# A change to a kernel

A Trainium2 kernel in Tile. Each change is traced through the code before it is run; then its result is given, and at the end why.

## The inputs

From the reference program:

~~~python
kernel_name = 'mk_adj_ffn_d1_adj_512_3b07e3'
def setup_inputs(seed: int = 0):
    np.random.seed(seed)
    _w = jnp.asarray
    def _rec_inputs():
        import jax
        import jax.numpy as jnp
        _gk = jax.random.key(seed)
        x = -0.0005207 + 1.001 * jax.random.normal(jax.random.fold_in(_gk, 1), (4096, 512), jnp.float32)
        _w = (1.0 + jnp.arange(4096, dtype=jnp.float32)) ** -0.5
        _w = _w / _w.mean()
        _pij = jnp.clip(0.00390625 * _w[:, None] * _w[None, :], 0.0, 1.0)
        _a = jax.random.uniform(jax.random.fold_in(_gk, 2), (4096, 4096)) < _pij
        _af = _a.astype(jnp.float32)
        adj = _af
        return x, adj
    x, adj = _rec_inputs()
    def _L0_gnn_setup():
        import jax, jax.numpy as jnp
        import numpy as np
        N = 4096
        INPUT_DIM = 512
        KEY_DIM = 64
        OUT_DIM = 512
        N_HEADS = 8
        IDENTITY_BIAS = 0.01
        MASK_VAL = 1e+16
        def _xavier(key, shape, gain=np.sqrt(2.0)):
            std = gain * np.sqrt(2.0 / (shape[-2] + shape[-1]))
            return jax.random.normal(key, shape, dtype=jnp.float32) * np.float32(std)
        key = jax.random.key(seed)
        kx, ka, kk, kq, kv, ko = jax.random.split(key, 6)
        node_matrix = jax.random.normal(kx, (N, INPUT_DIM), dtype=jnp.float32)
        adjacency_matrix = jax.random.bernoulli(ka, 0.01, (N, N)).astype(jnp.float32)
        Wks = _xavier(kk, (N_HEADS, INPUT_DIM, KEY_DIM))
        Wqs = _xavier(kq, (N_HEADS, INPUT_DIM, KEY_DIM))
        Wvs = _xavier(kv, (N_HEADS, INPUT_DIM, KEY_DIM))
        Wo = _xavier(ko, (N_HEADS, KEY_DIM, OUT_DIM))
        return {'node_matrix': node_matrix, 'adjacency_matrix': adjacency_matrix, 'Wks': Wks, 'Wqs': Wqs, 'Wvs': Wvs, 'Wo': Wo}
    _L0_gnn_all = _L0_gnn_setup()
    _L0_gnn_in = {k: v for k, v in _L0_gnn_all.items() if k in ('Wks', 'Wqs', 'Wvs', 'Wo', )}
    del _L0_gnn_all
    def _L0_ffn_setup():
        import jax, jax.numpy as jnp
        import numpy as np
        B, T, D = (4, 2048, 512)
        E, H, K = (8, 512, 2)
        key = jax.random.key(seed)
        ks = jax.random.split(key, 8)
        s_in = 1.0 / np.sqrt(D)
        s_h = 1.0 / np.sqrt(H)
        return {'x': jax.random.normal(ks[0], (B, T, D), dtype=jnp.float32), 'Wg': jax.random.uniform(ks[1], (D, E), jnp.float32, -s_in, s_in), 'bg': jax.random.uniform(ks[2], (E,), jnp.float32, -s_in, s_in), 'W1': jax.random.uniform(ks[3], (E, D, H), jnp.float32, -s_in, s_in), 'b1': jax.random.uniform(ks[4], (E, H), jnp.float32, -s_in, s_in), 'W2': jax.random.uniform(ks[5], (E, H, H), jnp.float32, -s_h, s_h), 'b2': jax.random.uniform(ks[6], (E, H), jnp.float32, -s_h, s_h)}
    _L0_ffn_all = _L0_ffn_setup()
    _L0_ffn_in = {k: v for k, v in _L0_ffn_all.items() if k in ('Wg', 'bg', 'W1', 'b1', 'W2', 'b2', )}
    del _L0_ffn_all
    return {
        "x": x,
        "adj": adj,
        "L0_gnn_Wks": _L0_gnn_in["Wks"],
        "L0_gnn_Wqs": _L0_gnn_in["Wqs"],
        "L0_gnn_Wvs": _L0_gnn_in["Wvs"],
        "L0_gnn_Wo": _L0_gnn_in["Wo"],
        "L0_ffn_Wg": _L0_ffn_in["Wg"],
        "L0_ffn_bg": _L0_ffn_in["bg"],
        "L0_ffn_W1": _L0_ffn_in["W1"],
        "L0_ffn_b1": _L0_ffn_in["b1"],
        "L0_ffn_W2": _L0_ffn_in["W2"],
        "L0_ffn_b2": _L0_ffn_in["b2"],
    }
~~~

## The kernel

This version passes the check below. Parts that the changes do not touch are left out, as marked.

~~~python
from contextlib import ExitStack
import concourse.bass as bass
import concourse.tile as tile
from concourse import mybir
from concourse.bass import ts
from concourse.masks import make_identity
from concourse._compat import with_exitstack
F32 = mybir.dt.float32
BF16 = mybir.dt.bfloat16
I32 = mybir.dt.int32
U16 = mybir.dt.uint16
AF = mybir.ActivationFunctionType
ALU = mybir.AluOpType
AX = mybir.AxisListType
PSUM = bass.MemoryType.PSUM
DRAM = bass.MemoryType.DRAM
P = 128
# ... lines 18 to 21 left out
ROOM = [
# ... lines 23 to 45 left out
):
    nc = tc.nc
    dram = ctx.enter_context(tc.tile_pool(name="dram", bufs=1, space=DRAM))
    flag_d = dram.tile([1, 1], I32, name="flag_d")
    fast(tc, dram, flag_d, x, adj, Wks, Wqs, Wvs, Wo, Wg, bg, W1, b1, W2, b2, out)
    with tc.tile_pool(name="flag", bufs=1) as fp:
# ... lines 52 to 62 left out
def _fast(ctx, tc, dram, flag_d, x, adj, Wks, Wqs, Wvs, Wo, Wg, bg, W1, b1, W2, b2, out):
    nc = tc.nc
    N, D = x.shape
    H, _, KD = Wks.shape
    E, _, HID = W1.shape
    DC = D // P
    HC = HID // P
    NT = N // P
    TB = 512
    TPB = TB // P
    NP = H * KD // P
    HD = H * KD
    NW = P // 16
    GL = 4
# ... lines 77 to 79 left out
    HALF = P // 2
    R = N + P
    NB = (2 * N + E * (P - 1)) // P
    W = D + 4
    ctx.enter_context(tc.manual_schedule())
    kv_d = dram.tile([N + 1, KVW], I32, name="kv_d")
    q_d = dram.tile([P, NP, N], F32, name="q_d")
    xs_d = dram.tile([E * R + P, W], F32, name="xs_d")
    const = ctx.enter_context(tc.tile_pool(name="const", bufs=1))
# ... lines 89 to 107 left out
    for i in range(NT):
        idx.append(const.tile([P, sum(ROOM[i])], I32, name=f"idx{i}"))
# ... lines 110 to 118 left out
    before = const.tile([P, E, E], F32, name="before")
# ... lines 120 to 126 left out
    def queue_lists(i, ohp, rp, psp, ptag):
        T = sum(ROOM[i])
        hold = {}
        def rows():
# ... lines 131 to 141 left out
            hold["ps"] = psp.tile([P, 2, T], F32, tag=ptag, name=f"pidx_{i}")
# ... lines 143 to 160 left out
        step = 8
# ... lines 162 to 165 left out
    def places(g, ind, lp, psp, ptag):
# ... lines 167 to 186 left out
        rank = lp.tile([P, GL, 3, NT], F32, tag="rank", name=f"rank_{g}")
# ... lines 188 to 204 left out
        place = lp.tile([P, GL, NT], F32, tag="place", name=f"place_{g}")
# ... lines 206 to 238 left out
    with ExitStack() as s1:
# ... lines 240 to 249 left out
        lp = s1.enter_context(tc.tile_pool(name="places", bufs=1))
# ... lines 251 to 264 left out
        work = s1.enter_context(tc.tile_pool(name="p1", bufs=2))
        block = s1.enter_context(tc.tile_pool(name="p1b", bufs=1))
        ps_t = s1.enter_context(tc.tile_pool(name="ps1t", bufs=1, space=PSUM))
        ps_m = s1.enter_context(tc.tile_pool(name="ps1m", bufs=3, space=PSUM))
# ... lines 269 to 329 left out
                xTs[b] = block.tile([P, DC, TB], F32, tag="xT", bufs=2, name=f"xT_{b}")
# ... lines 331 to 348 left out
        def keep_masks(i, pwd):
# ... lines 350 to 363 left out
            if i == NT // 2 - 1 or i == NT - 1:
                h0 = 0 if i < NT // 2 else NT // 2
# ... lines 366 to 372 left out
        LEAD = 4
        upto = [0] + [min(NT, -(-(i + 1) * NT // (NT - LEAD))) for i in range(NT)]
# ... lines 375 to 377 left out
        for i in range(NT):
# ... lines 379 to 381 left out
            while loaded < min(NT, upto[i + 1] + 2):
# ... lines 383 to 391 left out
            got = [(k, masks(k)) for k in range(upto[i], upto[i + 1])]
            run_jobs(4)
            for k, pwd in got:
                keep_masks(k, pwd)
            xT = xTs[b]
            pk = ps_m.tile([P, HD], F32, tag="mm", name=f"pk_{i}")
            pv = ps_m.tile([P, HD], F32, tag="mm", name=f"pv_{i}")
            for c in range(DC):
                nc.tensor.matmul(
                    pk, xT[:, c, ts(t, P)], w["k"][:, c, :], start=(c == 0), stop=(c == DC - 1)
                )
            for c in range(DC):
                nc.tensor.matmul(
                    pv, xT[:, c, ts(t, P)], w["v"][:, c, :], start=(c == 0), stop=(c == DC - 1)
# ... lines 406 to 408 left out
            kvr = work.tile([P, 2 * HD], F32, tag="kvr", name=f"kvr_{i}")
            nc.scalar.copy(kvr[:, :HD], pk)
            nc.vector.tensor_copy(kvr[:, HD:], pv)
            nc.sync.dma_start(out=kv_d[1 + i * P : 1 + (i + 1) * P, : 2 * HD], in_=kvr.bitcast(I32))
            run_jobs(3)
            if t == TPB - 1:
                qT = block.tile([P, NP, TB], F32, tag="qT", name=f"qT_{b}")
                for p in range(NP):
                    pq = ps_m.tile([P, TB], F32, tag="mm", name=f"pq_{b}_{p}")
                    for c in range(DC):
                        nc.tensor.matmul(
                            pq, w["q"][:, c, ts(p, P)], xT[:, c, :],
                            start=(c == 0), stop=(c == DC - 1),
                        )
                    nc.scalar.mul(qT[:, p, :], pq, KD ** -0.5)
                nc.sync.dma_start(out=q_d[:, :, ts(b, TB)], in_=qT)
        run_jobs(len(list_jobs))
    tail = ctx.enter_context(tc.tile_pool(name="tail", bufs=1))
    wff = ctx.enter_context(tc.tile_pool(name="wff", bufs=1))
    w1 = wff.tile([P, E, DC, HID], F32, name="w1")
    xs_ = {}
# ... lines 430 to 450 stand in the diff
            a_ = [("a", k) for k in range(ta)]
            b_ = [("b", ta + tm + k) for k in range(tb)]
            while a_ or b_:
                if a_:
                    order.append(a_.pop(0))
# ... lines 456 to 478 stand in the diff
        def gather(s):
            st = steps[s]
            g = kvp.tile([P, KVW], I32, tag="kv", name=f"kv_{s}")
            i = st["i"]
            if st["kind"] == "own":
                nc.sync.dma_start(
                    out=g[:, : 2 * HD], in_=kv_d[1 + i * P : 1 + (i + 1) * P, : 2 * HD]
                )
            else:
                nc.gpsimd.indirect_dma_start(
                    out=g, out_offset=None, in_=kv_d,
                    in_offset=bass.IndirectOffsetOnAxis(
                        ap=idx[i][:, st["at"] : st["at"] + 1], axis=0
                    ),
# ... lines 493 to 503 stand in the diff
            g, i = st["kv"], st["i"]
            pk = ps_k.tile([P, NP, P], F32, tag="k", name=f"pkT_{s}")
            for p in range(NP):
                nc.tensor.transpose(pk[:, p, :], g[:, ts(p, P)], ident)
            kT = step.tile([P, NP, P], F32, tag="kT", name=f"kT_{s}")
            nc.scalar.copy(kT, pk)
            st["kT"] = kT
            if st["kind"] == "own":
                wv, bv = own_words[:, i, :], bits
            else:
                wv = st["wv"][:, i * NW : (i + 1) * NW]
                bv = bits
                if st["kind"] == "a":
                    wv, bv = wv[:, : NW // 2], bits[:, : NW // 2]
                elif st["kind"] == "b":
                    wv, bv = wv[:, NW // 2 :], bits[:, NW // 2 :]
            nw = bv.shape[1]
            t = step.tile([P, NW, 16], U16, tag="t", bufs=4, name=f"t_{s}")
            nc.vector.tensor_tensor(
                t[:, :nw], wv.unsqueeze(2).to_broadcast([P, nw, 16]), bv, op=ALU.bitwise_and
            )
            st["t"] = t[:, :nw].rearrange("p w k -> p (w k)")
            if st["kind"] == "own":
                m = step.tile([P, P], F32, tag="m", bufs=2, name=f"m_{s}")
                nc.vector.scalar_tensor_tensor(
                    m, st["t"], 0.0, eye, op0=ALU.is_gt, op1=ALU.add
# ... lines 530 to 563 stand in the diff
                nc.vector.scalar_tensor_tensor(
# ... lines 565 to 606 stand in the diff
            [NT - 4, NT - 3], [NT - 2], [NT - 1]
        ]
        group_of = {i: g for g, m in enumerate(groups) for i in m}
        gst = {}
        def end_of(i, n):
            hold = {}
            def copy_o():
                o = mid.tile([P, NP, P], F32, tag="osb", name=f"osb_{i}")
                nc.scalar.copy(o, os_[i])
                hold["o"] = o
            def flip(k):
                pt = ps_m.tile([P, 4, P], F32, tag="m", name=f"paT_{i}_{k}")
                for h in range(4):
                    nc.tensor.transpose(pt[:, h, :], accs[i][:, 4 * k + h, :], ident)
                nc.vector.tensor_reduce(
                    sums[:, i, 4 * k : 4 * k + 4], pt, axis=AX.X, op=ALU.add
                )
            def spread():
# ... lines 625 to 631 stand in the diff
                for p in range(NP):
                    nc.tensor.transpose(pr[:, p, :], hold["rb"][:, ts(p, P)], ident)
                on = mid.tile([P, NP, P], F32, tag="on", name=f"on_{i}")
                nc.vector.tensor_mul(on, hold["o"], pr)
                hold["on"] = on
            def project(c):
                if c == 0:
                    hold["py"] = ps_m.tile([P, D], F32, tag="m", name=f"py_{i}")
                nc.tensor.matmul(
                    hold["py"], hold["on"][:, c, :], wo[:, c, :],
                    start=(c == 0), stop=(c == NP - 1),
                )
            def residual():
                g = group_of[i]
                m = groups[g]
                xi = xs_[i][:, :D]
                nc.vector.tensor_add(xi, xi, hold["py"])
                nc.sync.dma_start(out=out[ts(i, P), :], in_=xi)
                if g not in gst:
                    gst[g] = small.tile([P, 2, 4], F32, tag="mvg", name=f"mvg_{g}")
                k = m.index(i)
# ... lines 653 to 669 stand in the diff
            hold = {}
            def root():
                mv = gst[g]
                var = small.tile([P, 4], F32, tag="var", name=f"var_{g}")
                nc.vector.tensor_scalar_add(var[:, :G], mv[:, 1, :G], EPS)
                half = small.tile([P, 4], I32, tag="half", name=f"half_{g}")
                nc.vector.tensor_single_scalar(
                    half[:, :G], var[:, :G].bitcast(I32), 1, op=ALU.logical_shift_right
                )
                y = small.tile([P, 4], F32, tag="root", name=f"root_{g}")
                nc.vector.tensor_scalar(
                    y[:, :G].bitcast(I32), half[:, :G], -1.0, float(RSQRT_MAGIC),
                    op0=ALU.mult, op1=ALU.add,
                )
                nc.vector.tensor_scalar_mul(var[:, :G], var[:, :G], -0.5)
                for k in range(3):
                    t = small.tile([P, 4], F32, tag="rt", name=f"rt_{g}_{k}")
                    nc.vector.tensor_mul(t[:, :G], y[:, :G], y[:, :G])
                    nc.vector.tensor_mul(t[:, :G], t[:, :G], var[:, :G])
                    nc.vector.scalar_tensor_tensor(
                        y[:, :G], t[:, :G], 1.5, y[:, :G], op0=ALU.add, op1=ALU.mult
                    )
                hold["y"] = y
                hold["l"] = small.tile([P, 4, E], F32, tag="l", name=f"l_{g}")
            def norm(k):
                xi = xs_[m[k]]
                nc.vector.tensor_scalar(
                    xi[:, :D], xi[:, :D], gst[g][:, 0, k : k + 1], hold["y"][:, k : k + 1],
                    op0=ALU.subtract, op1=ALU.mult,
                )
                nc.gpsimd.iota(xi[:, D : D + 1].bitcast(I32), pattern=[[0, 1]],
                               base=m[k] * P, channel_multiplier=1)
            def flip(k):
                i = m[k]
                pt = ps_m.tile([P, DC, P], F32, tag="m", name=f"px_{i}")
                for c in range(DC):
                    nc.tensor.transpose(pt[:, c, :], xs_[i][:, ts(c, P)], ident)
                xT = mid.tile([P, DC, P], F32, tag="x2T", name=f"x2T_{i}")
                nc.scalar.copy(xT, pt)
                hold["xT", k] = xT
            def gate(k):
                i = m[k]
                pl = ps_m.tile([P, E], F32, tag="m", name=f"pl_{i}")
                for c in range(DC):
                    nc.tensor.matmul(
                        pl, hold["xT", k][:, c, :], wg[:, c, :],
                        start=(c == 0), stop=(c == DC - 1),
# ... lines 717 to 737 stand in the diff
                nc.vector.tensor_single_scalar(chosen[:, :G], r, 2.0, op=ALU.is_lt)
                upto = small_tile("upto", [5, E], BF16)
                nc.vector.tensor_copy(upto[:, 0], count)
# ... lines 741 to 772 stand in the diff
                nc.vector.reciprocal(w2_[:, 0, :G], more[:, :G])
                nc.vector.tensor_mul(w2_[:, 1, :G], less[:, :G], w2_[:, 0, :G])
                nc.vector.tensor_sub(w2_[:, 0, :G], w2_[:, 0, :G], w2_[:, 1, :G])
                for k in range(G):
                    xi = xs_[m[k]]
                    nc.vector.tensor_copy(xi[:, D + 1 : D + 2], slot[:, 0, k : k + 1])
                    nc.vector.tensor_copy(xi[:, D + 2 : D + 4], w2_[:, :, k])
            def scatter(k, j):
                nc.gpsimd.memset(tick, 0.0)
                s = nc.gpsimd.indirect_dma_start(
                    out=xs_d,
                    out_offset=bass.IndirectOffsetOnAxis(
                        ap=hold["slot"][:, j, k : k + 1], axis=0
                    ),
                    in_=xs_[m[k]], in_offset=None,
                )
                for t in scatters:
                    tc.declare_no_dep(s.ins, t.ins, reason="other rows")
                scatters.append(s)
            at(n, root)
# ... lines 793 to 806 stand in the diff
                    n += 1
        AHEAD = 8
        tick = small.tile([1, 1], F32, bufs=1, name="tick")
        wo = mid.tile([P, NP, D], F32, name="wo")
        nc.scalar.dma_start(
            out=wo, in_=Wo.rearrange("h k o -> (h k) o").rearrange("(c p) o -> p c o", p=P)
# ... lines 813 to 819 stand in the diff
            while issued < min(upto, S):
                st = steps[issued]
                if st["k"] == 0:
                    if st["i"] == 0:
                        load_q(0)
                    if st["i"] + 1 < NT:
                        load_q(st["i"] + 1)
                gather(issued)
                issued += 1
# ... lines 829 to 835 stand in the diff
        turn_upto(3)
# ... lines 837 to 856 stand in the diff
                for e in range(E):
                    nc.scalar.dma_start(
                        out=w2[:, e], in_=W2[e].rearrange("(c p) f -> p c f", p=P)
                    )
            n += 1
        pn = ps_m.tile([P, E], F32, tag="m", name="pn")
        nc.tensor.matmul(pn, ones, count, start=True, stop=True)
        number = tail.tile([P, E], F32, name="number")
        nc.vector.tensor_copy(number, pn)
        fl = tail.tile([P, NT, H], F32, name="fl")
        nc.vector.tensor_single_scalar(fl, sums, SUM_MIN, op=ALU.is_ge)
        nc.vector.scalar_tensor_tensor(
# ... lines 869 to 871 left out
        nc.vector.tensor_reduce(
            fine[:, 0:1], fl.rearrange("p t h -> p (t h)"), axis=AX.X, op=ALU.min
        )
        nc.vector.tensor_reduce(fine[:, 1:2], over, axis=AX.X, op=ALU.max)
# ... lines 876 to 880 left out
        bad_i = tail.tile([1, 1], I32, name="bad_i")
        nc.vector.tensor_single_scalar(bad_i, pb[:1], 0.5, op=ALU.is_gt)
        nc.sync.dma_start(out=flag_d, in_=bad_i)
        full = tail.tile([P, NT], F32, name="full")
        nc.gpsimd.iota(full, pattern=[[P, NT]], base=0, channel_multiplier=0,
                       allow_small_or_imprecise_dtypes=True)
        more = tail.tile([P, E, NT], F32, name="more")
        nc.vector.tensor_tensor(
            more, number.unsqueeze(2).to_broadcast([P, E, NT]),
            full.unsqueeze(1).to_broadcast([P, E, NT]), op=ALU.is_gt,
        )
        tiles_e = tail.tile([P, E], F32, name="tiles_e")
        nc.vector.tensor_reduce(tiles_e, more, axis=AX.X, op=ALU.add)
        none = tail.tile([P, E], F32, name="none")
        nc.vector.memset(none, 0.0)
        upto = tail.tile([P, E], F32, name="upto_e")
        nc.vector.tensor_tensor_scan(
            upto, tiles_e, none, initial=0.0, op0=ALU.add, op1=ALU.add
# ... lines 899 to 903 left out
        nc.vector.tensor_tensor(
            past, nth.unsqueeze(2).to_broadcast([P, NB, E]),
            upto.unsqueeze(1).to_broadcast([P, NB, E]), op=ALU.is_ge,
        )
        expert = tail.tile([P, NB], F32, name="expert")
        nc.vector.tensor_reduce(expert, past, axis=AX.X, op=ALU.add)
        nc.vector.tensor_mul(past, past, tiles_e.unsqueeze(1).to_broadcast([P, NB, E]))
        first = tail.tile([P, NB], F32, name="first")
        nc.vector.tensor_reduce(first, past, axis=AX.X, op=ALU.add)
# ... lines 913 to 930 left out
    for e in range(E):
        last = nc.values_load(
# ... lines 933 to 939 left out
    with ExitStack() as s4:
        work = s4.enter_context(tc.tile_pool(name="p4", bufs=2))
# ... lines 942 to 944 left out
        ps_t = s4.enter_context(tc.tile_pool(name="ps_t", bufs=2, space=PSUM))
# ... lines 946 to 961 left out
        def turn(b):
# ... lines 963 to 965 left out
            xT = work.tile([P, DC, P], F32, tag="xT", name=f"xT4_{b}")
# ... lines 967 to 1027 left out
def general(ctx, tc, x, adj, Wks, Wqs, Wvs, Wo, Wg, bg, W1, b1, W2, b2, out):
    nc = tc.nc
    N, D = x.shape
    H, _, KD = Wks.shape
    E, _, HID = W1.shape
    DC = D // P
    HC = HID // P
    NT = N // P
    TB = 512
    NTB = N // TB
    TPB = TB // P
    NP = H * KD // P
# ... lines 1040 to 1043 left out
    const = ctx.enter_context(tc.tile_pool(name="const", bufs=1))
    dram = ctx.enter_context(tc.tile_pool(name="dram", bufs=1, space=DRAM))
# ... lines 1046 to 1070 left out
    with tc.tile_pool(name="kv", bufs=1) as kv:
        kT = kv.tile([P, NP, N], F32, name="kT")
        v = kv.tile([P, NT, H * KD], F32, name="v")
        with tc.tile_pool(name="wqkv", bufs=1) as wp, tc.tile_pool(
            name="p1", bufs=3
        ) as work, tc.tile_pool(name="p1b", bufs=2) as block, tc.tile_pool(
            name="ps1t", bufs=2, space=PSUM
        ) as ps_t, tc.tile_pool(name="ps1", bufs=4, space=PSUM) as ps:
# ... lines 1079 to 1086 left out
            for b in range(NTB):
                xT = block.tile([P, DC, TB], F32, tag="xT", name=f"xT_{b}")
# ... lines 1089 to 1119 left out
        with tc.tile_pool(name="wo", bufs=1) as wop, tc.tile_pool(
            name="adj", bufs=NQ + 1
        ) as adjp, tc.tile_pool(name="sc", bufs=2 * NQ) as scp, tc.tile_pool(
            name="pT", bufs=3
        ) as pTp, tc.tile_pool(name="p2", bufs=2) as work, tc.tile_pool(
            name="p2o", bufs=1
        ) as single, tc.tile_pool(name="small", bufs=3) as small, tc.tile_pool(
            name="ps_s", bufs=2, space=PSUM
        ) as ps_s, tc.tile_pool(name="ps_t", bufs=2, space=PSUM) as ps_t, tc.tile_pool(
            name="ps_o", bufs=1, space=PSUM
        ) as ps_o, tc.tile_pool(name="ps_e", bufs=1, space=PSUM) as ps_e:
# ... lines 1131 to 1154 left out
            def scores(i, h):
                pr, r0 = divmod(h * KD, P)
                if h == 0:
                    rinv[i] = work.tile([P, H], F32, tag="rinv", name=f"rinv_{i}")
                s, top = [], None
                for j in range(NQ):
                    pss = ps_s.tile([P, QW], F32, tag="s", name=f"ps_{i}_{h}_{j}")
                    for m in range(QW // 512):
                        nc.tensor.matmul(
                            pss[:, ts(m, 512)],
                            q_in[i][r0 : r0 + KD, pr, :],
                            kT[r0 : r0 + KD, pr, j * QW + m * 512 : j * QW + (m + 1) * 512],
                            start=True, stop=True,
                        )
                    sj = scp.tile([P, QW], F32, tag="s", name=f"s_{i}_{h}_{j}")
                    new = small.tile([P, 1], F32, tag=f"top{j}", name=f"top_{i}_{h}_{j}")
                    nc.vector.tensor_tensor_reduce(
                        out=sj, in0=pss, in1=bias[i][j], scale=1.0,
                        scalar=-3.0e38 if top is None else top,
                        op0=ALU.add, op1=ALU.max, accum_out=new,
                    )
                    top = new
                    s.append(sj)
                neg = small.tile([P, 1], F32, tag="neg", name=f"neg_{i}_{h}")
                nc.vector.tensor_scalar_mul(neg, top, -1.0)
                sums = small.tile([P, NQ], F32, tag="sums", name=f"sums_{i}_{h}")
                for j in range(NQ):
                    nc.scalar.activation(
                        s[j], s[j], AF.Exp, bias=neg, accum_out=sums[:, j : j + 1]
                    )
                total = small.tile([P, 1], F32, tag="total", name=f"total_{i}_{h}")
                nc.vector.reduce_sum(total, sums, axis=AX.X)
                nc.vector.reciprocal(rinv[i][:, h : h + 1], total)
                return s
            def values(i, h, s):
                if h == 0:
                    po[i] = ps_o.tile([P, H, KD], F32, tag="o", name=f"po_{i}")
                def flip(g):
                    pt = ps_t.tile([P, GT, P], F32, tag="t", name=f"pt_{i}_{h}_{g}")
                    for k in range(GT):
                        j, c = divmod((g * GT + k) * P, QW)
                        nc.tensor.transpose(pt[:, k, :], s[j][:, c : c + P], ident)
                    sT = pTp.tile([P, GT, P], F32, tag="sT", name=f"sT_{i}_{h}_{g}")
                    if g % 2:
                        nc.scalar.copy(sT, pt)
                    else:
                        nc.vector.tensor_copy(sT, pt)
                    return sT
                sT = flip(0)
                for g in range(NG):
                    nxt = flip(g + 1) if g + 1 < NG else None
                    for k in range(GT):
                        m = g * GT + k
                        nc.tensor.matmul(
                            po[i][:, h, :], sT[:, k, :], v[:, m, ts(h, KD)],
                            start=(m == 0), stop=(m == NT - 1),
                        )
                    sT = nxt
# ... lines 1213 to 1218 left out
            def project(i, o):
                xt = x_in.pop(i)
                pt = ps_e.tile([P, NP, P], F32, tag="e", name=f"poT_{i}")
                for c in range(NP):
                    nc.tensor.transpose(pt[:, c, :], o[:, ts(c, P)], ident)
                oT = single.tile([P, NP, P], F32, tag="oT", name=f"oT_{i}")
                nc.scalar.copy(oT, pt)
                py = ps_e.tile([P, D], F32, tag="e", name=f"py_{i}")
                for c in range(NP):
                    nc.tensor.matmul(
                        py, oT[:, c, :], wo[:, c, :], start=(c == 0), stop=(c == NP - 1)
                    )
                nc.vector.tensor_add(xt, xt, py)
                nc.gpsimd.dma_start(out=out[ts(i, P), :], in_=xt)
# ... lines 1233 to 1236 left out
            for n, (i, h) in enumerate(items):
                if h == 1 and i + 1 < NT:
                    load(i + 1)
                ahead = scores(*items[n + 1]) if n + 1 < len(items) else None
# ... lines 1241 to 1250 left out
    W = D + 2
    xs_d = dram.tile([E * R + P, W], F32, name="xs_d")
    with tc.tile_pool(name="wffn", bufs=1) as wp, tc.tile_pool(name="route", bufs=1) as rp:
# ... lines 1254 to 1273 left out
        before = rp.tile([P, E, E], F32, name="before")
# ... lines 1275 to 1286 left out
        with tc.tile_pool(name="p3", bufs=3) as work, tc.tile_pool(
            name="p3s", bufs=3
        ) as small, tc.tile_pool(name="ps3t", bufs=2, space=PSUM) as ps_t, tc.tile_pool(
            name="ps3", bufs=2, space=PSUM
        ) as ps, tc.tile_pool(name="ps3p", bufs=2, space=PSUM) as ps_p:
            for i in range(NT):
# ... lines 1293 to 1300 left out
                xT = work.tile([P, DC, P], F32, tag="xT", name=f"x2T_{i}")
                transposed(ps_t, xT, xn, f"b{i}")
                pl = ps.tile([P, E], F32, tag="l", name=f"pl_{i}")
# ... lines 1304 to 1309 left out
                own = l.unsqueeze(2).to_broadcast([P, E, E])
                other = l.unsqueeze(1).to_broadcast([P, E, E])
                ahead = small.tile([P, E, E], F32, tag="ahead", name=f"ahead_{i}")
                nc.vector.tensor_tensor(ahead, other, own, op=ALU.is_gt)
                same = small.tile([P, E, E], F32, tag="same", name=f"same_{i}")
# ... lines 1315 to 1317 left out
                rank = small.tile([P, E], F32, tag="rank", name=f"rank_{i}")
                nc.vector.tensor_reduce(rank, ahead, axis=AX.X, op=ALU.add)
                chosen = small.tile([P, E], BF16, tag="chosen", name=f"chosen_{i}")
                nc.vector.tensor_single_scalar(chosen, rank, 2.0, op=ALU.is_lt)
                pp = ps_p.tile([P, E], F32, tag="p", name=f"pp_{i}")
# ... lines 1323 to 1325 left out
                place = small.tile([P, E], F32, tag="place", name=f"place_{i}")
                nc.vector.tensor_add(place, pp, start_e)
                top = small.tile([P, 2], F32, tag="top", name=f"top_{i}")
                slot = small.tile([P, 2], F32, tag="slot", name=f"slot_{i}")
                for k in range(2):
                    is_k = small.tile([P, E], F32, tag=f"is{k}", name=f"is{k}_{i}")
                    nc.vector.tensor_single_scalar(is_k, rank, float(k), op=ALU.is_equal)
                    got = small.tile([P, E], F32, tag=f"got{k}", name=f"got{k}_{i}")
# ... lines 1334 to 1337 left out
                    got = small.tile([P, E], F32, tag=f"at{k}", name=f"at{k}_{i}")
# ... lines 1339 to 1342 left out
                slot_i = small.tile([P, 2], I32, tag="slot_i", name=f"slot_i_{i}")
                nc.vector.tensor_copy(slot_i, slot)
                less = small.tile([P, 1], F32, tag="less", name=f"less_{i}")
# ... lines 1346 to 1363 left out
            full = rp.tile([P, NT], F32, name="full")
# ... lines 1365 to 1375 left out
            upto = rp.tile([P, E], F32, name="upto")
            nc.vector.tensor_tensor_scan(
                upto, tiles_e, none, initial=0.0, op0=ALU.add, op1=ALU.add
# ... lines 1379 to 1406 left out
        for e in range(E):
            last = nc.values_load(
# ... lines 1409 to 1415 left out
        with tc.tile_pool(name="p4", bufs=2) as work, tc.tile_pool(
            name="ps_x", bufs=2, space=PSUM
        ) as ps_x, tc.tile_pool(name="ps_h", bufs=2, space=PSUM) as ps_h, tc.tile_pool(
            name="ps_t", bufs=2, space=PSUM
        ) as ps_t, tc.tile_pool(name="ps_y", bufs=2, space=PSUM) as ps_y:
# ... lines 1421 to 1436 left out
            def turn(b):
                xT = work.tile([P, DC, P], F32, tag="xT", name=f"xT4_{b}")
# ... lines 1439 to 1495 left out
def kernel(**inputs):
# ... lines 1497 to 1503 left out
    for name in _INS:
        a = _np.ascontiguousarray(inputs[name])
        arrays[f"in_{name}_dram"] = a
        args.append(
            nc.dram_tensor(
# ... lines 1509 to 1511 left out
    for i, (shape, dtype) in enumerate(_OUTS):
        dt = _mybir.dt.from_np(_np.dtype(dtype))
        args.append(nc.dram_tensor(f"out_{i}_dram", shape, dt, kind="ExternalOutput").ap())
# ... lines 1515 to 1518 left out
~~~

## The check

Each version is built for the chip and then run in the instruction-level simulator with its race detector on. The run must end, and the outputs must be finite and agree with the reference within bounds. A version can fail by a data race, a semaphore race, a deadlock, NaN or inf, wrong values, a read of memory that it has not written, or a refusal by the build. The simulator fills memory that was never written with NaN and refuses most reads of bytes that still belong to an earlier tile. Tile gives a tile its slot at its first write; tiles of one tag take their slots in the order in which the code first writes them, while other ready work may be reordered; a deadlock over slots is found when the kernel is built.

## Change 1, to the kernel above

~~~diff
--- before.py
+++ after.py
@@ -430,21 +430,16 @@
     scatters = []
     with ExitStack() as s2:
         ps_m = s2.enter_context(tc.tile_pool(name="ps_m", bufs=2, space=PSUM))
-        ps_o = s2.enter_context(tc.tile_pool(name="ps_o", bufs=2, space=PSUM))
-        small = s2.enter_context(tc.tile_pool(name="small", bufs=2, side="right"))
+        ps_o = s2.enter_context(tc.tile_pool(name="ps_o", bufs=1, space=PSUM))
+        small = s2.enter_context(tc.tile_pool(name="small", bufs=3, side="right"))
         mid = s2.enter_context(tc.tile_pool(name="mid", bufs=1, side="right"))
         s3 = ExitStack()
-        ps_s = s3.enter_context(tc.tile_pool(name="ps_s", bufs=3, space=PSUM))
+        ps_s = s3.enter_context(tc.tile_pool(name="ps_s", bufs=2, space=PSUM))
         ps_k = s3.enter_context(tc.tile_pool(name="ps_k", bufs=1, space=PSUM))
         kvp = s3.enter_context(tc.tile_pool(name="kvp", bufs=9))
         step = s3.enter_context(tc.tile_pool(name="step", bufs=3))
         qp = s3.enter_context(tc.tile_pool(name="qp", bufs=1))
-        NQB = 3
-        qzs = [qp.tile([P, NP, 2, P], F32, name=f"qz{k}") for k in range(NQB)]
-        for q in qzs:
-            nc.gpsimd.memset(q[:KD, :, 1], 0.0)
-            nc.gpsimd.memset(q[KD:, :, 0], 0.0)
-        steps, units = [], []
+        steps = []
         for i in range(NT):
             ta, tm, tb = ROOM[i]
             order = [("own", None)] + [("mid", ta + k) for k in range(tm)]
@@ -456,23 +451,7 @@
                 if b_:
                     order.append(b_.pop(0))
             for k, (kind, at) in enumerate(order):
-                s = len(steps)
                 steps.append(dict(i=i, kind=kind, at=at, k=k, last=k == len(order) - 1))
-                for u in range(2 if kind in ("own", "mid") else 1):
-                    units.append((s, u))
-        first_unit, last_unit = {}, {}
-        for n, (s, u) in enumerate(units):
-            first_unit.setdefault(steps[s]["i"], n)
-            last_unit[steps[s]["i"]] = n
-        last_of = {}
-        for s, st in enumerate(steps):
-            if st["kind"] in ("own", "mid"):
-                last_of[st["i"], 0] = last_of[st["i"], 1] = s
-            else:
-                last_of[st["i"], 0 if st["kind"] == "a" else 1] = s
-        unit_at = {}
-        for n, (s, u) in enumerate(units):
-            unit_at.setdefault(s, n)
         later = {}
         def at(n, job):
             later.setdefault(n, []).append(job)
@@ -493,11 +472,12 @@
                 )
             st["kv"] = g.bitcast(F32)
             st["wv"] = g[:, 2 * HD :].bitcast(U16)
+        qs = {}
         def load_q(i):
-            q = qzs[i % NQB]
-            nc.sync.dma_start(out=q[:KD, :, 0], in_=q_d[:KD, :, ts(i, P)])
-            nc.sync.dma_start(out=q[KD:, :, 1], in_=q_d[KD:, :, ts(i, P)])
-            xs_[i] = mid.tile([P, W], F32, tag="x", bufs=8, name=f"x_{i}")
+            qs[i] = qp.tile([P, NP, P], F32, tag="q", bufs=3, name=f"q_{i}")
+            nc.sync.dma_start(out=qs[i], in_=q_d[:, :, ts(i, P)])
+        def load_xi(i):
+            xs_[i] = mid.tile([P, W], F32, tag="x", bufs=9, name=f"x_{i}")
             nc.sync.dma_start(out=xs_[i][:, :D], in_=x[ts(i, P), :])
         def turn(s):
             st = steps[s]
@@ -530,34 +510,37 @@
                 )
                 st["m"] = m
         accs, os_ = {}, {}
-        def scores(n):
-            s, u = units[n]
+        def scores(s):
             st = steps[s]
             i, kind = st["i"], st["kind"]
-            qz = qzs[i % NQB]
-            ps = ps_s.tile([P, HD], F32, tag="s", name=f"ps_{n}")
+            q, kT = qs[i], st["kT"]
             full = kind in ("own", "mid")
+            nq = P if full else HALF
+            h0 = HALF if kind == "b" else 0
+            ps = ps_s.tile([P, 2, HD], F32, tag="s", name=f"ps_{s}")
+            for p in range(NP):
+                for r in range(2):
+                    for c in range(2):
+                        nc.tensor.matmul(
+                            ps[c * HALF : (c + 1) * HALF, r, p * nq : (p + 1) * nq],
+                            kT[r * KD : (r + 1) * KD, p, c * HALF : (c + 1) * HALF],
+                            q[r * KD : (r + 1) * KD, p, h0 : h0 + nq],
+                            start=True, stop=True,
+                        )
+            e = step.tile([P, H, P], F32, tag="e", bufs=2, name=f"e_{s}")
+            pr = step.tile([P, H, P], F32, tag="pr", bufs=4, name=f"pr_{s}")
+            shape = [P, H, nq]
             if full:
-                for k in range(2):
-                    p = 2 * u + k
-                    nc.tensor.matmul(
-                        ps[:, k * 2 * P : (k + 1) * 2 * P], st["kT"][:, p, :],
-                        qz[:, p].rearrange("p a q -> p (a q)"), start=True, stop=True,
-                    )
+                e3, p3 = e, pr
+                nc.scalar.activation(
+                    e.rearrange("p h q -> p (h q)"), ps.rearrange("p r f -> p (r f)"), AF.Exp
+                )
             else:
-                h0 = 0 if kind == "a" else HALF
-                for p in range(NP):
-                    nc.tensor.matmul(
-                        ps[:, p * P : (p + 1) * P], st["kT"][:, p, :],
-                        qz[:, p, :, h0 : h0 + HALF], start=True, stop=True,
-                    )
-            e = step.tile([P, HD], F32, tag="e", bufs=2, name=f"e_{n}")
-            nc.scalar.activation(e, ps, AF.Exp)
-            pr = step.tile([P, HD], F32, tag="pr", bufs=4, name=f"pr_{n}")
-            nq = P if full else HALF
-            nh = HD // nq
-            shape = [P, nh, nq]
-            e3, p3 = e.rearrange("p (h q) -> p h q", q=nq), pr.rearrange("p (h q) -> p h q", q=nq)
+                e3 = e.rearrange("p h q -> p (h q)")[:, :HD].rearrange("p (h q) -> p h q", q=nq)
+                p3 = pr.rearrange("p h q -> p (h q)")[:, :HD].rearrange("p (h q) -> p h q", q=nq)
+                nc.scalar.activation(
+                    e3.rearrange("p (r a) q -> p r (a q)", r=2), ps[:, :, : HD // 2], AF.Exp
+                )
             if kind == "own":
                 nc.vector.tensor_mul(p3, e3, st["m"].unsqueeze(1).to_broadcast(shape))
             else:
@@ -565,42 +548,32 @@
                     p3, st["t"].unsqueeze(1).to_broadcast(shape), 0.0, e3,
                     op0=ALU.is_gt, op1=ALU.mult,
                 )
-            st.setdefault("pr", {})[u] = pr
+            st["pr"] = p3
             if kind == "own":
-                if u == 0:
-                    accs[i] = mid.tile([P, H, P], F32, tag="acc", bufs=2, name=f"acc_{i}")
+                accs[i] = mid.tile([P, H, P], F32, tag="acc", bufs=2, name=f"acc_{i}")
                 return
             acc = accs[i]
             if st["k"] == 1:
-                nc.vector.tensor_add(
-                    acc[:, 4 * u : 4 * u + 4],
-                    p3, steps[s - 1]["pr"][u].rearrange("p (h q) -> p h q", q=nq),
-                )
+                nc.vector.tensor_add(acc, p3, steps[s - 1]["pr"])
             elif full:
-                nc.vector.tensor_add(acc[:, 4 * u : 4 * u + 4], acc[:, 4 * u : 4 * u + 4], p3)
+                nc.vector.tensor_add(acc, acc, p3)
             else:
-                h0 = 0 if kind == "a" else HALF
-                nc.vector.tensor_add(
-                    acc[:, :, h0 : h0 + HALF], acc[:, :, h0 : h0 + HALF], p3
-                )
-        def values(n):
-            s, u = units[n]
+                nc.gpsimd.tensor_add(acc[:, :, h0 : h0 + HALF], acc[:, :, h0 : h0 + HALF], p3)
+        def values(s):
             st = steps[s]
             i, kind = st["i"], st["kind"]
             full = kind in ("own", "mid")
-            if kind == "own" and u == 0:
+            if kind == "own":
                 os_[i] = ps_o.tile([P, NP, P], F32, tag="o", name=f"o_{i}")
-            o, g, pr = os_[i], st["kv"], st["pr"][u]
+            o, g, p3 = os_[i], st["kv"], st["pr"]
             nq = P if full else HALF
             h0 = HALF if kind == "b" else 0
-            heads = range(4 * u, 4 * u + 4) if full else range(H)
-            for k, h in enumerate(heads):
+            for h in range(H):
                 p, hd = divmod(h, 2)
                 nc.tensor.matmul(
                     o[hd * KD : (hd + 1) * KD, p, h0 : h0 + nq],
-                    g[:, HD + h * KD : HD + (h + 1) * KD],
-                    pr[:, k * nq : (k + 1) * nq],
-                    start=(kind == "own" and u == 0 and p == 0), stop=st["last"],
+                    g[:, HD + h * KD : HD + (h + 1) * KD], p3[:, hd * NP + p, :],
+                    start=(kind == "own" and p == 0), stop=st["last"],
                     skip_group_check=True,
                 )
         groups = [list(range(g, g + 4)) for g in range(0, NT - 4, 4)] + [
@@ -625,7 +598,11 @@
                 r = small.tile([P, H], F32, tag="rinv", name=f"rinv_{i}")
                 nc.vector.reciprocal(r, sums[:, i, :])
                 rb = mid.tile([P, H, KD], F32, tag="rb", bufs=1, name=f"rb_{i}")
-                nc.scalar.copy(rb, r.unsqueeze(2).to_broadcast([P, H, KD]))
+                nc.scalar.copy(
+                    rb.rearrange("q (p r) k -> q p r k", r=2),
+                    r.rearrange("q (r p) -> q p r", r=2).unsqueeze(3)
+                    .to_broadcast([P, NP, 2, KD]),
+                )
                 hold["rb"] = rb.rearrange("p h k -> p (h k)")
             def scale():
                 pr = ps_m.tile([P, NP, P], F32, tag="m", name=f"prT_{i}")
@@ -653,17 +630,17 @@
                 stats = small.tile([P, nc.vector.BN_STATS_DIM], F32, tag="stats", name=f"sb_{i}")
                 nc.vector.bn_stats(stats, xi)
                 nc.vector.bn_aggr(gst[g][:, :, k], stats)
-            at(n + 1, copy_o)
+            copy_o()
             at(n + 1, lambda: flip(0))
             at(n + 2, lambda: flip(1))
-            at(n + 2, spread)
-            at(n + 4, scale)
+            at(n + 3, spread)
+            at(n + 5, scale)
             for c in range(NP):
-                at(n + 6 + c, lambda c=c: project(c))
-            at(n + 6 + NP - 1, residual)
+                at(n + 7 + c, lambda c=c: project(c))
+            at(n + 7 + NP - 1, residual)
             g = group_of[i]
             if i == groups[g][-1]:
-                route(g, n + 6 + NP)
+                route(g, n + 7 + NP)
         def route(g, n):
             m = groups[g]
             G = len(m)
@@ -717,21 +694,20 @@
                     )
                 nc.vector.tensor_add(hold["l"][:, k, :], pl, bg_sb)
             def small_tile(name, shape, dt=F32):
-                return small.tile([P] + shape, dt, tag=name, bufs=1, name=f"{name}_{g}")
-            def rank():
-                for k in range(G):
-                    l = hold["l"][:, k]
-                    own = l.unsqueeze(2).to_broadcast([P, E, E])
-                    other = l.unsqueeze(1).to_broadcast([P, E, E])
-                    ahead = small.tile([P, E, E], F32, tag="ahead", name=f"ahead_{g}_{k}")
-                    nc.vector.tensor_tensor(ahead, other, own, op=ALU.is_gt)
-                    same = small.tile([P, E, E], F32, tag="same", name=f"same_{g}_{k}")
-                    nc.vector.tensor_tensor(same, other, own, op=ALU.is_equal)
-                    nc.vector.tensor_mul(same, same, before)
-                    nc.vector.tensor_add(ahead, ahead, same)
-                    if k == 0:
-                        hold["rank"] = small_tile("rank", [4, E])
-                    nc.vector.tensor_reduce(hold["rank"][:, k], ahead, axis=AX.X, op=ALU.add)
+                return small.tile([P] + shape, dt, tag=name, bufs=3, name=f"{name}_{g}")
+            def rank(k):
+                l = hold["l"][:, k]
+                own = l.unsqueeze(2).to_broadcast([P, E, E])
+                other = l.unsqueeze(1).to_broadcast([P, E, E])
+                ahead = small.tile([P, E, E], F32, tag="ahead", name=f"ahead_{g}_{k}")
+                nc.vector.tensor_tensor(ahead, other, own, op=ALU.is_gt)
+                same = small.tile([P, E, E], F32, tag="same", name=f"same_{g}_{k}")
+                nc.vector.tensor_tensor(same, other, own, op=ALU.is_equal)
+                nc.vector.tensor_mul(same, same, before)
+                nc.vector.tensor_add(ahead, ahead, same)
+                if k == 0:
+                    hold["rank"] = small_tile("rank", [4, E])
+                nc.vector.tensor_reduce(hold["rank"][:, k], ahead, axis=AX.X, op=ALU.add)
             def place():
                 r = hold["rank"][:, :G]
                 chosen = small_tile("chosen", [4, E], BF16)
@@ -741,32 +717,44 @@
                 for k in range(G):
                     nc.vector.tensor_add(upto[:, k + 1], upto[:, k], chosen[:, k])
                 nc.vector.tensor_copy(count, upto[:, G])
+                hold["chosen"], hold["upto"] = chosen, upto
+            def number_places():
+                chosen, upto = hold["chosen"], hold["upto"]
                 pp = ps_m.tile([P, 4, E], F32, tag="m", name=f"pp_{g}")
                 nc.tensor.matmul(pp[:, :G], below, chosen[:, :G], start=True, stop=False)
                 nc.tensor.matmul(pp[:, :G], ones, upto[:, :G], start=False, stop=True)
                 pl = small_tile("place", [4, E])
+                hold["pp"], hold["pl"] = pp, pl
+            def keep_places():
+                pp, pl = hold["pp"], hold["pl"]
                 nc.vector.tensor_add(
                     pl[:, :G], pp[:, :G], start_e.unsqueeze(1).to_broadcast([P, G, E])
                 )
                 hold["place"] = pl
-            def pick():
+            def pick(j):
                 r, l, pl = hold["rank"][:, :G], hold["l"][:, :G], hold["place"][:, :G]
-                top = small_tile("top", [2, 4])
-                slot = small_tile("slot", [2, 4])
-                for j in range(2):
-                    is_j = small_tile(f"is{j}", [4, E])
-                    nc.vector.tensor_single_scalar(is_j[:, :G], r, float(j), op=ALU.is_equal)
-                    got = small_tile(f"got{j}", [4, E])
-                    nc.vector.tensor_mul(got[:, :G], is_j[:, :G], l)
-                    nc.vector.tensor_reduce(top[:, j, :G], got[:, :G], axis=AX.X, op=ALU.add)
-                    nc.vector.tensor_mul(is_j[:, :G], is_j[:, :G], pl)
-                    nc.vector.tensor_reduce(slot[:, j, :G], is_j[:, :G], axis=AX.X, op=ALU.add)
-                slot_i = small.tile([P, 2, 4], I32, tag="slot_i", bufs=2, name=f"slot_i_{g}")
-                nc.vector.tensor_copy(slot_i[:, :, :G], slot[:, :, :G])
-                hold["slot"] = slot_i
+                if j == 0:
+                    hold["top"], hold["sl"] = small_tile("top", [2, 4]), small_tile("slot", [2, 4])
+                    hold["slot"] = small.tile(
+                        [P, 2, 4], I32, tag="slot_i", bufs=3, name=f"slot_i_{g}"
+                    )
+                top, slot = hold["top"], hold["sl"]
+                is_j = small_tile(f"is{j}", [4, E])
+                nc.vector.tensor_single_scalar(is_j[:, :G], r, float(j), op=ALU.is_equal)
+                got = small_tile(f"got{j}", [4, E])
+                nc.vector.tensor_mul(got[:, :G], is_j[:, :G], l)
+                nc.vector.tensor_reduce(top[:, j, :G], got[:, :G], axis=AX.X, op=ALU.add)
+                nc.vector.tensor_mul(is_j[:, :G], is_j[:, :G], pl)
+                nc.vector.tensor_reduce(slot[:, j, :G], is_j[:, :G], axis=AX.X, op=ALU.add)
+                nc.vector.tensor_copy(hold["slot"][:, j, :G], slot[:, j, :G])
+            def weigh():
+                top = hold["top"]
                 less = small_tile("less", [4])
                 nc.vector.tensor_sub(less[:, :G], top[:, 1, :G], top[:, 0, :G])
                 nc.scalar.activation(less[:, :G], less[:, :G], AF.Exp)
+                hold["less"] = less
+            def finish():
+                less, slot = hold["less"], hold["sl"]
                 more = small_tile("more", [4])
                 nc.vector.tensor_scalar_add(more[:, :G], less[:, :G], 1.0)
                 w2_ = small_tile("w2_", [2, 4])
@@ -793,14 +781,19 @@
             n += 1
             for k in range(G):
                 at(n, lambda k=k: norm(k))
-                at(n + 1, lambda k=k: flip(k))
-                at(n + 3, lambda k=k: gate(k))
+                at(n + 2, lambda k=k: flip(k))
+                at(n + 4, lambda k=k: gate(k))
+                at(n + 5, lambda k=k: rank(k))
                 n += 1
-            n += 4
-            at(n, rank)
-            at(n + 1, place)
-            at(n + 3, pick)
-            n += 4
+            n += 5
+            at(n, place)
+            at(n + 2, number_places)
+            at(n + 3, keep_places)
+            at(n + 4, lambda: pick(0))
+            at(n + 5, lambda: pick(1))
+            at(n + 6, weigh)
+            at(n + 8, finish)
+            n += 9
             for k in range(G):
                 for j in range(2):
                     at(n, lambda k=k, j=j: scatter(k, j))
@@ -813,7 +806,7 @@
         )
         for e in range(E):
             nc.scalar.dma_start(out=w1[:, e], in_=W1[e].rearrange("(c p) f -> p c f", p=P))
-        U, S = len(units), len(steps)
+        S = len(steps)
         issued = 0
         def issue(upto):
             nonlocal issued
@@ -829,7 +822,7 @@
         turned = 0
         def turn_upto(n):
             nonlocal turned
-            while turned < S and unit_at[turned] <= n:
+            while turned < min(S, n + 1):
                 turn(turned)
                 turned += 1
         issue(AHEAD)
@@ -837,20 +830,21 @@
         scores(0)
         scores(1)
         n = 0
-        while n < U or any(k >= n for k in later):
-            if n + 2 < U:
+        while n < S or any(k >= n for k in later):
+            if n + 2 < S:
                 scores(n + 2)
-            if n < U:
+            if n < S:
                 values(n)
-                s, u = units[n]
-                if n == last_unit[steps[s]["i"]]:
-                    end_of(steps[s]["i"], n)
+                if steps[n]["k"] == 3:
+                    load_xi(steps[n]["i"])
+                if steps[n]["last"]:
+                    end_of(steps[n]["i"], n)
             for job in later.pop(n, []):
                 job()
-            if n < U:
-                issue(units[n][0] + AHEAD)
+            if n < S:
+                issue(n + 1 + AHEAD)
                 turn_upto(n + 4)
-            if n == U:
+            if n == S:
                 s3.close()
                 w2p = ctx.enter_context(tc.tile_pool(name="w2p", bufs=1))
                 w2 = w2p.tile([P, E, HC, D], F32, name="w2")
~~~

### Trace

1. The hunks, in order.
 - Pools: `ps_o` 2→1, `ps_s` 3→2, `small` 2→3. The `qz` tiles and the units tables go.
 - `load_q` uses tag `q` with three buffers. `load_xi` is separate, and tag `x` has 9.
 - `scores` has 64-row matmuls into `[P, 2, HD]`, a wider `e` and `pr`, and some `acc` adds on GpSimd.
 - `values` uses `p3[:, hd * NP + p, :]`. `spread` reorders heads.
 - `end_of` calls `copy_o()` at once and moves later jobs by one.
 - `route`: `flip` n+2, `gate` n+4, `rank` per k, and `place` and `pick` split. `small_tile` has 3 buffers.
 - The main loop counts steps, not units.

2. PSUM space. `ps_m` is 2 × 2 KiB, `ps_o` 1 bank, `ps_s` 2 × 4 KiB = 4 banks, `ps_k` 1. The sum is 2+1+4+1 = 8 banks of 8, so it fits exactly.

3. Do the small score matmuls collide? `ps[c * HALF : (c + 1) * HALF, r, ...]` gives r=0 the first bank and r=1 the second. The Trainium skill's PSUM page forbids different row tiles in one bank and quadrant at once, and allows column tiles in disjoint partitions. Here the row tile r fixes the bank and c fixes partitions 0–63 or 64–127. Each output is written once with `start=True`, so a cleared bit loses no sum. Closed.

4. Shapes and head order. Full: column p·128 of bank r becomes head index r·4+p in `e`. Half: `nq`=64, 256 columns per bank, and `ps[:, :, : HD // 2]` is [P,2,256], matching `p r (a q)` with a=4. `values` takes head h=2p+hd from `hd * NP + p`. `sums` holds (r p) order, and `spread` maps it through `"q (r p) -> q p r"` into `rb` as (p r), which is natural. `q` is now 64 rows of its own head, so no zero fill is needed. At `k == 1` the step is "mid", since `order` starts own, mid, and both operands are [P,8,128].

5. Does `values` keep its sums? `start=(kind == "own" and p == 0)` fires for h=0 (partitions 0–63) and h=1 (64–127), before any other write in those quadrants. p=1..3 then find clear bits and overwrite. Later steps accumulate. Closed.

6. One `o` buffer: `copy_o()` is emitted in the iteration of the last `values`, ahead of the next own step's `values`. The reader therefore precedes the next writer.

7. GpSimd add: `acc` and `p3` are both SBUF, so the engine rule on PSUM is met. Tile tracks the order against the VectorE adds and the transposes.

8. Lengths. How many steps L has a tile of rows? `ROOM` is left out. From the inputs, w at row 3600 is about 0.53. The union of neighbours of 128 such rows is about 850 columns, at least 7 lists of 128; with own, L is at least about 8 late in the run and larger early. An exact L cannot be read.

9. Single-buffer tiles in `mid`. `osb`: written at end n, read at n+5; the next write is at n+L. `on`: n+5 to n+10; next n+L+5. Both hold for L≥8. `x` with 9 buffers: the last group tile ends at N; x_{4g} is freed by scatters at N+30 and N+31, while x_{4g+9} loads at N+4+5L ≥ N+44. Closed.

10. `pp` now lives from `number_places` (N+23 for G=4) to N+24. With `py` live and a third `ps_m` write between, both slots would be held. The third write would need `end_j` at N+21..N+23 with its own L 8 or 9; two or three late lengths do not add to that (16–18, 24–27). No fault found there.

11. `x2T`: `mid.tile([P, DC, P], F32, tag="x2T", ...)` gives no `bufs`, so one slot. With n0=N+12, flips are at N+14..N+17 and gates at N+16..N+19. The copy into `x2T_1` (flip(1), N+15) needs gate(0), N+16, to finish reading. Meanwhile `px_1` keeps one of two `ps_m` slots. Gate(0) needs a slot for `pl`.

12. Is the other slot free then? The next tile's `py` lives from N+L+7 to N+L+10.
 - L=8: `project(0)` at N+15 follows flip(1). At N+16, gate(0) finds `px_1` and `py` holding both slots. `px_1` waits for gate(0); `py` waits for `project(3)` and `residual` at N+18.
 - L=9: flip(2) and then `project(0)` at N+16; gate(1) at N+17 is stuck the same way.
 - L=10: flip(3) and then `project(0)` at N+17; gate(2) at N+18 is stuck.
 - L=11: `project(0)` at N+18 comes after gate(2), so there is no cycle.

13. The same test on the old version: flips N+12..15, gates N+14..17, `py` from N+L+6 with L in units. The cycle needs L≤9 units. Own and each mid step count twice, so a tile of 8 steps already has at least 10 units. The old version therefore escapes, and counting in steps removes that margin.

14. Can the cycle be broken? The remaining `project` matmuls depend on neither slot. If the TensorE and VectorE orders let them and `residual` pass the blocked gate, `residual` frees `py`. `tc.manual_schedule()` is called in `_fast`; an order kept as written would not allow this. The text shown does not define that call, so this point remains open.

15. Space: `q` falls 12→6 KiB, `e` +4, `pr` +8, `x` +2, `small` a few KiB. The net is roughly +10 KiB; the whole total cannot be formed because const and tail lines are left out.

16. Weighing: arithmetic, banks and head order close. The exposed place is the two `ps_m` slots shared by `px`, `pl` and a held `py` after the seventh group, where the following tile likely has 8 to 10 steps. The forecast is a slot deadlock at the build, tempered by possible reordering and by the unseen `ROOM`.

Verdict before the run: it deadlocks (chance of passing: 46 in 100).

### Result

The version deadlocked.

~~~text
DeadlockException: Deadlock detected!
Tile x2T_19_21390 (needed by I-21391, InstTensorCopy from kernel.py::685) is waiting for a slot of tag 'x2T' of pool 'mid' (bufs=1); all of that tag's slots are held by x2T_18_21326.
Tile pl_18_21446 (needed by I-21447, InstMatmult from kernel.py::691) is waiting for a slot of tag 'm' of pool 'ps_m' (bufs=2); all of that tag's slots are held by px_19_21385, py_20_21392.
If the tiles on a line above must be live at the same time, raise bufs= for their tag or give some of them another tag.
  line 1509, in kernel: with _tile.TileContext(nc) as tc:
~~~

## Trying a fix

Step 12 found it, in its L=10 case: `px_19` waits for the one `x2T` slot of `x2T_18`, and with `py_20` fills both `ps_m` slots before gate(2) writes `pl_18`. The new `n + 4` keeps two flips ahead; `n + 3` puts each gate before the next flip, without space.

~~~diff
--- before.py
+++ after.py
@@ -783,5 +783,5 @@
                 at(n, lambda k=k: norm(k))
                 at(n + 2, lambda k=k: flip(k))
-                at(n + 4, lambda k=k: gate(k))
+                at(n + 3, lambda k=k: gate(k))
                 at(n + 5, lambda k=k: rank(k))
                 n += 1
~~~

`gate(k)` is queued in an earlier pass than `flip(k + 1)`, so it runs first in their shared iteration. `x2T` is then free, and `px` never waits on code behind `pl`. `rank(k)` still follows its gate. No byte is added. What remains is `pp` overlapping `py` with a third write, which likely list lengths avoid, a space total resting on left-out lines, and wrong values or a race that the deadlock hid. Chance of passing: 84 in 100.

The patched version passed the check.

The run confirms that with `gate` at `n + 3` the build ends and the outputs agree, with no second fault that the check can see behind the deadlock; the version was not run on a chip. The patch removes the cycle itself, whatever the list lengths: each `gate(k)` is written before `flip(k + 1)` needs the one `x2T` slot. It gives up one iteration between each flip and its gate, so `flip(k + 1)` no longer runs ahead of `gate(k)`. The slack for `pp` rests, as the forecast says, on list lengths left out of the text.

## Why change 1 failed

The deciding rule, that a write waits while all slots of its tag are held, comes from the message. That the tile after the group has 10 steps is inferred from the names held.

The same one-slot `x2T` stands in the passing kernel. Jobs were counted there in units, own and mid steps twice, so 10 steps made at least 12 units, beyond the limit of 9 in step 13.

On a chip. The build stops while the instructions are being ordered, so no program exists and nothing reaches a chip.

The trace in hindsight. The forecast of a slot deadlock was right, by the real cause. Steps 11 and 12 decided it, and the limit of 9 units in step 13 recounts correctly.

Step 16 is false in "after the seventh group": the message names tiles 18 to 20, so it is the group 16 to 19, the fifth.

Step 8 and the step counts in step 16 rested on an estimate, as `ROOM` is left out. Step 14's open doubt is settled: no reordering freed `py_20`. Step 15's sum was partial; the first build stopped on slots, and the patched version, which adds no bytes, passed. Its pass also agrees with step 10, which found no fault in the life of `pp`.

To carry over. When a change alters the unit in which delayed jobs are counted, replay which tiles of each shared tag are live together, and check whether the release of one depends, for example through another tag whose slots are all held, on a later write of that same tag.
